# A change to a kernel

A Trainium2 kernel in raw Bass. Each change is traced through the code before it is run; then its result is given, and at the end why.

## The inputs

From the reference program:

~~~python
kernel_name = 'mk_metaformer_d1_conv_nchw256_r4_eb007f'
~~~

The reference program's inputs, by name, type and shape:

~~~text
x: float32 [2, 64, 16, 16]
L0_conv_w_qk: float32 [128, 64]
L0_conv_g_qk: float32 [128]
L0_conv_b_qk: float32 [128]
L0_conv_m_qk: float32 [128]
L0_conv_v_qk: float32 [128]
L0_conv_w_v: float32 [64, 64]
L0_conv_g_v: float32 [64]
L0_conv_b_v: float32 [64]
L0_conv_m_v: float32 [64]
L0_conv_v_v: float32 [64]
L0_conv_w_p: float32 [64, 64]
L0_conv_g_p: float32 [64]
L0_conv_b_p: float32 [64]
L0_conv_m_p: float32 [64]
L0_conv_v_p: float32 [64]
L0_ffn_Wr: float32 [64, 8]
L0_ffn_br: float32 [8]
L0_ffn_ln_g: float32 [8, 64]
L0_ffn_ln_b: float32 [8, 64]
L0_ffn_W1: float32 [8, 64, 256]
L0_ffn_b1: float32 [8, 256]
L0_ffn_W2: float32 [8, 256, 64]
L0_ffn_b2: float32 [8, 64]
~~~

## The kernel

This version passes the check below. Parts that the changes do not touch are left out, as marked.

~~~python
from contextlib import ExitStack
import numpy as np
import concourse.bass as bass
from concourse import mybir
F32 = mybir.dt.float32
F32R = mybir.dt.float32r
BF16 = mybir.dt.bfloat16
U32 = mybir.dt.uint32
ALU = mybir.AluOpType
ACT = mybir.ActivationFunctionType
AX = mybir.AxisListType
P = 128
B, C, N = 2, 64, 256
HEADS, HD = 8, 8
AREAS = 4
T = N // AREAS
HALVES = 2
NH = N // HALVES
AH = AREAS // HALVES
HP = HEADS // 2
E, HID = 8, 256
CH = E * HID // P
CE = HID // P
EP = E // 2
# ... lines 25 to 28 left out
MEAN_D = IDENT + P
HMASK = MEAN_D + 1
IOTA = HMASK + HEADS
QSCALE = IOTA + E
FOLD = QSCALE + 8
BMASK = FOLD + C
NCONST = BMASK + B
# ... lines 36 to 47 stand in the diff
def bias_col(p, k, i):
    return (p * CE + k) * 2 + i
def metaformer(nc, x_split, x_double, consts, params, wqkv, wproj, w1, w2, out):
    ctx = ExitStack()
    with ctx:
        def sb(name, shape, dt=F32):
            return ctx.enter_context(nc.sbuf_tensor(name, shape, dt))
        def sem(name):
            return ctx.enter_context(nc.semaphore(name))
        xs = sb("xs", [P, N + P + B])
        xd = sb("xd", [P, B, N])
# ... lines 59 to 65 stand in the diff
        w2s = sb("w2s", [P, CH, C])
        warm = sb("warm", [P, P], BF16)
        neghalf = sb("neghalf", [P, 4])
        xc = sb("xc", [P, N])
        sq = sb("sq", [P, N])
        vare = sb("vare", [P, HALVES, B])
        rstd = sb("rstd", [P, HALVES, B])
        xn = sb("xn", [P, N])
        ks = sb("ks", [P, N])
        qs = sb("qs", [P, N])
        kr = sb("kr", [P, N])
# ... lines 77 to 83 stand in the diff
        bnst0 = sb("bnst0", [P, 8])
        bnms = sb("bnms", [P, 4])
        bnst = sb("bnst", [P, 8])
        ptot = sb("ptot", [P, 1])
        cpt = sb("cpt", [P, 1])
        rowmax = sb("rowmax", [P, 2, HEADS])
        sdif = sb("sdif", [P, 2, HEADS, T])
        prob = sb("prob", [P, 2, HEADS * T])
        rsum = sb("rsum", [P, AREAS, HEADS])
        rz = sb("rz", [P, AREAS, HEADS])
# ... lines 94 to 97 left out
        xc2 = sb("xc2", [P, HALVES, B, NH])
        sq2 = sb("sq2", [P, HALVES, B, NH])
        var2 = sb("var2", [P, HALVES, 2, B])
        rstd2 = sb("rstd2", [P, HALVES, 2, B])
        xn2 = sb("xn2", [P, HALVES, B * NH])
        lgs = sb("lgs", [P, HALVES, B, E])
        lg = sb("lg", [P, HALVES, B, E])
        top = sb("top", [P, HALVES, B, 8])
        topi = sb("topi", [P, HALVES, B, 8], U32)
        dif = sb("dif", [P, HALVES, B])
# ... lines 108 to 120 stand in the diff
        XC = [bank[7], bank[6]]
        VARB = [bank[5], bank[4]]
        RB = [bank[3], bank[2]]
        QP = [bank[0], bank[4]]
# ... lines 125 to 163 stand in the diff
            sp.dma_start(xs[:, :], x_split).then_inc(l_xs, 16)
            sp.dma_start(par[:, :], params).then_inc(l_par, 16)
            sp.dma_start(wq[:, :, :], wqkv).then_inc(l_wq, 16)
            sp.dma_start(cst[:, :], consts).then_inc(l_cst, 16)
            sp.dma_start(wp[:, :], wproj).then_inc(l_wp, 16)
            sp.dma_start(w1s[:, :], w1).then_inc(l_w1, 16)
# ... lines 170 to 175 stand in the diff
        @block.gpsimd
        def _(pool):
# ... lines 178 to 184 stand in the diff
                pool.wait_ge(v_bn, 1)
                pool.tensor_tensor(bnr[:, :], bnv[:, :], neghalf[:, :], ALU.pow)\
                    .then_inc(g_bnr, 1)
            def norm1(f):
# ... lines 189 to 209 stand in the diff
                                   neghalf[:, 0:B], ALU.pow).then_inc(g_rstd2, 1)
            def k_masked(a):
                pool.wait_ge(l_cst, 16)
                pool.wait_ge(a_kaff, 1)
                pool.tensor_tensor(
# ... lines 215 to 247 stand in the diff
                act.wait_ge(g_warm, 1)
                act.activation(tiny[:, :], warm[:, 0:1], ACT.Exp)
            def squares1(f):
                act.wait_ge(p_xc, f + 1)
# ... lines 252 to 254 left out
            def k_out(f):
                act.wait_ge(p_k, f + 1)
                act.wait_ge(v_bn, 5)
                act.activation(ks[:, f * NH:(f + 1) * NH], KP[f][:, 0:NH], ACT.Copy, scale=bnst[:, 1:2])\
                    .then_inc(a_ks, 1)
            def q_out(f):
                act.wait_ge(p_q, f + 1)
                act.wait_ge(v_bn, 5)
                act.activation(qs[:, f * NH:(f + 1) * NH], QP[f][:, 0:NH], ACT.Copy, scale=bnst[:, 0:1])\
                    .then_inc(a_qs, 1)
            def k_shifted():
# ... lines 266 to 283 stand in the diff
                        a = AH * f + i
                        act.activation(vblk[rows, HP * a:HP * (a + 1), cols],
                                       VP[f][i * T:(i + 1) * T, 0:P].rearrange("p (a c) -> p a c", c=32)[:, :, cols],
                                       ACT.Copy).then_inc(a_v, 1)
            def exp(a):
                act.wait_ge(v_sub, a + 1)
                if a >= 2:
                    act.wait_ge(p_t, a - 1)
# ... lines 292 to 294 left out
            def turned(a):
                act.wait_ge(p_t, a + 1)
                if a >= 2:
                    act.wait_ge(p_o, a - 1)
                act.activation(probT[:, a % 2].rearrange("p h i -> p (h i)"), PT[a % 2][:, :],
                               ACT.Copy).then_inc(a_pt, 1)
            def inverse_sums(f):
                act.wait_ge(p_rz, f + 1)
                act.wait_ge(p_o, AH * (f + 1))
                act.activation(rzs[:, f, :], OT[f][:, AH * P:2 * AH * P], ACT.Copy,
                               scale=bnst[:, 2:3]).then_inc(a_rzs, 1)
# ... lines 306 to 312 stand in the diff
                    act.activation(wps[:, b].rearrange("p k o -> p (k o)"), MISC[:, 0:2 * P], ACT.Copy,
                                   scale=cst[:, BMASK + b:BMASK + b + 1]).then_inc(a_wps, 1)
            def squares2(f):
                act.wait_ge(p_xc2, f + 1)
                act.wait_ge(v_ptot, 2)
                act.activation(sq2[:, f].rearrange("p b n -> p (b n)"), XC2[f][:, 0:B * NH],
                               ACT.Square, bias=cpt[:, 0:1]).then_inc(a_sq2, 1)
            def tanh(f):
                act.wait_ge(v_top, 5 * f + 5)
# ... lines 322 to 337 stand in the diff
                               bias=cpt[:, 0:1]).then_inc(xc2_ready, 1)
            def gelu_table():
                act.activation(tiny[:, :], warm[:, 0:1], ACT.Gelu)
            exp_table()
            squares1(0)
# ... lines 343 to 349 stand in the diff
            v_blocks(0)
# ... lines 351 to 357 stand in the diff
            turned(1)
            inverse_sums(0)
            exp(2)
            squares2(0)
            centred2(0)
            turned(2)
            exp(3)
            turned(3)
            gelu_table()
            inverse_sums(1)
            tanh(0)
            gelu(0, 0)
            centred2(1)
            squares2(1)
            gelu(0, 1)
            gelu(0, 2)
            tanh(1)
            gelu(0, 3)
            gelu(1, 0)
            gelu(1, 1)
            gelu(1, 2)
            gelu(1, 3)
        @block.vector
        def _(dve):
            def bn_variance():
                dve.wait_ge(l_par, 16)
                dve.tensor_scalar(bnv[:, :], par[:, VAR:VAR + 4], EPS_BN, None, ALU.add).then_inc(v_bn, 1)
            def bn_scale():
                dve.wait_ge(g_bnr, 1)
# ... lines 387 to 401 left out
            def centred1(f):
                dve.wait_ge(p_xc, f + 1)
                if f == 0:
                    dve.wait_ge(a_sq, 1)
                dve.tensor_copy(xc[:, f * NH:(f + 1) * NH], XC[f][:, 0:NH]).then_inc(v_xc, 1)
            def variance1(f):
                dve.wait_ge(p_var, f + 1)
                dve.tensor_scalar(vare[:, f, :], VARB[f][:, 0:B], EPS_C, None, ALU.add)\
                    .then_inc(v_vare, 1)
            def normed1(f):
                dve.wait_ge(p_rb, f + 1)
                dve.wait_ge(v_xc, 2)
                dve.tensor_tensor(xn[:, f * NH:(f + 1) * NH], xc[:, f * NH:(f + 1) * NH],
                                  RB[f][:, 0:NH], ALU.mult).then_inc(v_xn, 1)
            def k_scaled(f):
                dve.wait_ge(a_ks, f + 1)
                dve.wait_ge(p_rb, f + 1)
                dve.tensor_tensor(kr[:, f * NH:(f + 1) * NH], ks[:, f * NH:(f + 1) * NH], RB[f][:, 0:NH],
                                  ALU.mult).then_inc(v_kr, 1)
            def q_scaled(f):
                dve.wait_ge(a_qs, f + 1)
                dve.wait_ge(p_rb, f + 1)
                dve.tensor_tensor(qr[:, f * NH:(f + 1) * NH], qs[:, f * NH:(f + 1) * NH], RB[f][:, 0:NH],
                                  ALU.mult).then_inc(v_qr, 1)
            def k_masked(a):
                dve.wait_ge(v_kr, a // AH + 1)
                dve.scalar_tensor_tensor(
                    out=kmask[:, a], in0=kr[:, None, a * T:(a + 1) * T].broadcast_to((P, HEADS, T)),
                    scalar=bnst[:, 5:6], in1=cst[:, HMASK:HMASK + HEADS, None].broadcast_to((P, HEADS, T)),
                    op0=ALU.add, op1=ALU.mult).then_inc(v_kmask, 1)
# ... lines 432 to 442 left out
            def prob_sum(a):
                dve.wait_ge(a_p, a + 1)
                dve.tensor_reduce(rsum[:, a, :], prob[:, a % 2, :].rearrange("p (h j) -> p h j", h=HEADS),
                                  AX.X, ALU.add).then_inc(v_sum, 1)
            def prob_inverse(f):
                areas = slice(AH * f, AH * (f + 1))
                dve.wait_ge(v_sum, AH * (f + 1))
                dve.reciprocal(rz[:, areas, :], rsum[:, areas, :]).then_inc(v_rz, 1)
            def prob_spread(f):
                areas = slice(AH * f, AH * (f + 1))
                dve.wait_ge(v_rz, f + 1)
                dve.tensor_copy(rzw[:, areas].rearrange("p a h r -> p (a h) r"),
                                rz[:, areas, :].rearrange("p a h -> p (a h)")[:, :, None]
                                .broadcast_to((P, AH * HEADS, P // HEADS))).then_inc(rzw_ready, 1)
            def normalise(f):
                dve.wait_ge(p_o, AH * (f + 1))
                dve.wait_ge(a_rzs, f + 1)
                dve.tensor_tensor(on[:, f].rearrange("p a b i -> p (a b i)"), OT[f][:, 0:AH * P],
                                  rzs[:, f, :], ALU.mult).then_inc(v_on, 1)
            def variance2(f):
                dve.wait_ge(p_var2, f + 1)
                dve.tensor_scalar(var2[:, f, 0, :], ROUT[f][:, AT[f]:AT[f] + B], 1.0 + EPS_T, EPS_T * EPS_T,
                                  ALU.mult, ALU.add).then_inc(v_var2, 1)
                dve.tensor_scalar(var2[:, f, 1, :], ROUT[f][:, AT[f]:AT[f] + B], EPS_T, None, ALU.add)\
                    .then_inc(v_var2, 1)
            def normed2(f):
                dve.wait_ge(p_rb2, f + 1)
                dve.wait_ge(xc2_ready, f + 1)
                dve.tensor_tensor(xn2[:, f, :], xc2[:, f].rearrange("p b n -> p (b n)"),
                                  XC2[f][:, 0:B * NH], ALU.mult).then_inc(v_xn2, 1)
            def router1(f):
                dve.wait_ge(p_lg, f + 1)
                dve.wait_ge(g_rstd2, 2 * f + 2)
                dve.tensor_tensor(lgs[:, f], ROUT[f][:, AT[f] + 64:AT[f] + 64 + B * E]
                                  .rearrange("p (b e) -> p b e", b=B),
                                  rstd2[:, f, 1, :, None].broadcast_to((P, B, E)), ALU.mult)\
                    .then_inc(v_lg, 1)
            def router2(f):
                dve.wait_ge(v_lg, 2 * f + 1)
                dve.tensor_tensor(lg[:, f], lgs[:, f], par[:, None, BR:BR + E].broadcast_to((P, B, E)),
                                  ALU.add).then_inc(v_lg, 1)
            def router3(f):
                dve.wait_ge(v_lg, 2 * f + 2)
                for b in range(B):
                    dve.max(top[:, f, b, :], lg[:, f, b, :]).then_inc(v_top, 1)
            def router4(f):
                dve.wait_ge(v_top, 5 * f + 2)
                for b in range(B):
                    dve.max_index(topi[:, f, b, :], top[:, f, b, :], lg[:, f, b, :]).then_inc(v_top, 1)
                dve.tensor_tensor(dif[:, f, :], top[:, f, :, 0], top[:, f, :, 1], ALU.subtract)\
                    .then_inc(v_top, 1)
            def router5(f):
                dve.wait_ge(v_top, 5 * f + 5)
                for i in range(2):
# ... lines 497 to 541 stand in the diff
                    .then_inc(v_ptot, 1)
                dve.tensor_copy(cpt[:, :], MISC[:, 386:387]).then_inc(v_ptot, 1)
            bn_variance()
            centred1(1)
# ... lines 546 to 568 left out
            prob_spread(0)
            score_max(2)
            score_sub(2)
            normalise(0)
# ... lines 573 to 582 stand in the diff
            router2(0)
# ... lines 584 to 629 stand in the diff
                pe.wait_ge(g_warm, 1)
                for _ in range(WARM):
                    fill(bank[0])
            def fill_later():
# ... lines 634 to 636 left out
                fill(bank[3])
            def centre1(f):
                pe.wait_ge(l_xs, 16)
                pe.matmul(XC[f][:, 0:NH], xs[:, CENTER:CENTER + P], xs[:, f * NH:(f + 1) * NH],
                          start=True, stop=True).then_inc(p_xc, 1)
            def var1_rows(f):
                pe.wait_ge(a_sq, f + 1)
                pe.matmul(VARB[f][:, 0:B], sq[:, f * NH:(f + 1) * NH], xs[:, MEAN_B:MEAN_B + B],
                          start=True, stop=True).then_inc(p_var, 1)
            def spread1(f):
                pe.wait_ge(l_cst, 16)
                pe.wait_ge(g_rstd, f + 1)
                for b in range(B):
                    mm = pe.matmul(RB[f][b * C:(b + 1) * C, 0:NH], rstd[:, f, b:b + 1].broadcast_to((P, C)),
                                   ident, start=True, stop=True)
                mm.then_inc(p_rb, 1)
            def project_k(f):
# ... lines 654 to 657 left out
                pe.matmul(KP[f][:, 0:NH], wq[:, 1, :], xc[:, f * NH:(f + 1) * NH], start=True, stop=True)\
                    .then_inc(p_k, 1)
            def project_q(f):
# ... lines 661 to 664 left out
                pe.matmul(QP[f][:, 0:NH], wq[:, 0, :], xc[:, f * NH:(f + 1) * NH], start=True, stop=True)\
                    .then_inc(p_q, 1)
            def project_v(f):
                pe.wait_ge(l_wq, 16)
                pe.wait_ge(v_xn, f + 1)
                pe.wait_ge(v_xc, 2)
                pe.wait_ge(a_sq, 2)
# ... lines 672 to 687 stand in the diff
                    pe.wait_ge(v_xn, a + 1)
                    pe.wait_ge(v_kr, a + 1)
                    pe.wait_ge(v_qr, a + 1)
                else:
                    pe.wait_ge(a_pt, a - 1)
                for h in range(HP):
                    mm = pe.transpose(PT[a % 2][:, h * P:(h + 1) * P], prob[:, a % 2, h * P:(h + 1) * P], ident)
                mm.then_inc(p_t, 1)
            def attend(a):
                f, i = a // AH, a % AH
                pe.wait_ge(a_pt, a + 1)
# ... lines 699 to 706 stand in the diff
                mm.then_inc(p_o, 1)
            def inverse_rows(f):
                pe.wait_ge(rzw_ready, f + 1)
# ... lines 710 to 716 stand in the diff
                mm.then_inc(p_rz, 1)
            def scale_wp():
                pe.wait_ge(wpr_ready, 1)
                pe.wait_ge(l_cst, 16)
                pe.wait_ge(a_v, 2 * AH)
                pe.matmul(MISC[:, 0:P], wpr[:, :], xs[0:C, None, CENTER:CENTER + C].broadcast_to((C, 2, C)),
                          start=True, stop=True)
                pe.matmul(MISC[:, P:2 * P], wpr[:, :], cst[0:C, None, FOLD:FOLD + C].broadcast_to((C, 2, C)),
                          start=True, stop=True).then_inc(p_wps, 1)
            def shift_of_v():
# ... lines 727 to 730 left out
                pe.matmul(MISC[:, 386:387], xs[:, CENTER:CENTER + P], bnst[:, 7:8], start=False, stop=True)\
                    .then_inc(p_pt, 1)
            def centre_residual(f):
# ... lines 734 to 736 left out
                else:
                    pe.wait_ge(a_v, 2 * AH * HALVES)
                pe.matmul(XC2[f][:, 0:B * NH], xs[:, CENTER:CENTER + P],
                          xd[:, :, f * NH:(f + 1) * NH], start=True, stop=False)
            def centre_projected(f):
                pe.wait_ge(a_wps, 2)
                pe.wait_ge(v_on, f + 1)
                for b in range(B):
                    mm = pe.matmul(XC2[f][:, b * NH:(b + 1) * NH], wps[:, b, 0, :], on[:, f, :, b, :],
                                   start=False, stop=(b == B - 1))
                mm.then_inc(p_xc2, 1)
            def var2_rows(f):
# ... lines 749 to 751 left out
                for b in range(B):
                    mm = pe.matmul(ROUT[f][:, AT[f] + b:AT[f] + b + 1], sq2[:, f, b, :], cst[:, MEAN_D:MEAN_D + 1],
                                   start=True, stop=True)
                mm.then_inc(p_var2, 1)
            def spread2(f):
                pe.wait_ge(g_rstd2, 2 * f + 1)
                pe.wait_ge(xc2_ready, f + 1)
                if f == 1:
                    pe.wait_ge(v_lg, 3)
                for b in range(B):
                    mm = pe.transpose(XC2[f][:, b * NH:(b + 1) * NH],
                                      rstd2[:, f, 0, b:b + 1].broadcast_to((P, P)), ident)
                mm.then_inc(p_rb2, 1)
            def logits(f):
                pe.wait_ge(xc2_ready, f + 1)
                pe.wait_ge(v_var2, 2 * f + 2)
                for b in range(B):
# ... lines 769 to 794 stand in the diff
                if n == 1:
                    pe.wait_ge(a_pt, AREAS)
                for k in range(CE):
# ... lines 798 to 844 stand in the diff
            fill(bank[2])
            var1_rows(0)
            var1_rows(1)
# ... lines 848 to 852 left out
            fill(bank[2])
            fill(bank[2])
            fill(bank[2])
            spread1(1)
            scores(0)
            scores(1)
            project_v(0)
# ... lines 860 to 878 stand in the diff
            turn(2)
            var2_rows(0)
            logits(0)
            spread2(0)
            turn(3)
            hidden(0, 0)
            attend(2)
            attend(3)
            inverse_rows(1)
# ... lines 888 to 919 stand in the diff
    first = np.zeros((P, P + B), np.float32)
    first[:, 0:P] = np.eye(P) - same / C
    first[:, P:P + B] = (row[:, None] // C == np.arange(B)) / C
    c = np.zeros((P, NCONST), np.float32)
# ... lines 924 to 930 stand in the diff
    c[:, BMASK:BMASK + B] = (row[:, None] // HD) % B == np.arange(B)
    return first, c
def kernel(**inputs):
    import concourse.bacc as bacc
    from concourse.bass_utils import run_bass_kernel_spmd
    a = {k.replace("L0_", ""): np.asarray(v) for k, v in inputs.items()}
    x = a["x"].reshape(B, C, N)
    split = lambda v: np.tile(v, 2)
    head = lambda v: np.repeat(v.reshape(HEADS, 1, HD), B, 1).reshape(P)
    par = np.zeros((P, NPAR), np.float32)
    for col, kind in ((GAMMA, "g"), (BETA, "b"), (MEAN, "m"), (VAR, "v")):
        qk = a[f"conv_{kind}_qk"]
        par[:, col] = split(qk[:C])
        par[:, col + 1] = split(qk[C:])
        par[:, col + 2] = head(a[f"conv_{kind}_v"])
# ... lines 946 to 954 stand in the diff
    wqkv = np.zeros((B, C, 3, P), np.float32)
    wv = np.zeros((B, C, HEADS, B, HD), np.float32)
    for b in range(B):
        wqkv[b, :, 0, b * C:(b + 1) * C] = a["conv_w_qk"][:C].T
# ... lines 959 to 964 stand in the diff
        "x_double": np.tile(x.transpose(1, 0, 2), (2, 1, 1)),
# ... lines 966 to 972 stand in the diff
    arrays = {k: np.ascontiguousarray(v) for k, v in arrays.items()}
    nc = bacc.Bacc("TRN2", target_bir_lowering=False, num_devices=1)
    aps = [nc.dram_tensor(k, v.shape, F32, kind="ExternalInput").ap() for k, v in arrays.items()]
    out = nc.dram_tensor("out", (P, N), F32, kind="ExternalOutput").ap()
    metaformer(nc, *aps, out)
    r = run_bass_kernel_spmd(nc, [arrays], core_ids=[0])
    got = np.asarray(r.results[0]["out"])
    return got.reshape(a["x"].shape)
~~~

## The check

Each version is built for the chip and then run in the instruction-level simulator with its race detector on. The run must end, and the outputs must be finite and agree with the reference within bounds. A version can fail by a data race, a semaphore race, a deadlock, NaN or inf, wrong values, a read of memory that it has not written, or a refusal by the build. The simulator fills memory that was never written with NaN and refuses most reads of bytes that still belong to an earlier tile.

## Change 1, to the kernel above

~~~diff
--- before.py
+++ after.py
@@ -36,12 +36,10 @@
 GAMMA, BETA, MEAN, VAR = 0, 4, 8, 12
 LNG = 16
 LNB = LNG + EP
-B2 = LNB + E
-B1 = B2 + EP
+B1 = LNB + EP
 BR = B1 + CH
 WR = BR + E
 NPAR = WR + E
-G_RING = 4
 WARM = 6
 def chunk(p, k, i):
     return (p + i * EP) * CE + k
@@ -59,7 +57,7 @@
         cst = sb("cst", [P, NCONST])
         par = sb("par", [P, NPAR])
         wq = sb("wq", [P, 3, P])
-        wp = sb("wp", [C, P])
+        wp = sb("wp", [C, P + C])
         wpr = sb("wpr", [C, P])
         wps = sb("wps", [P, B, 2, P])
         w1s = sb("w1s", [P, EP * HID])
@@ -77,7 +75,7 @@
         qr = sb("qr", [P, N])
         kaff = sb("kaff", [P, AH, T])
         kmask = sb("kmask", [P, AREAS, HEADS, T])
-        qblk = sb("qblk", [P, AREAS, B, T])
+        qaff = sb("qaff", [P, N])
         vblk = sb("vblk", [P, AREAS * HP, 32])
         bnv = sb("bnv", [P, 4])
         bnr = sb("bnr", [P, 4])
@@ -108,13 +106,12 @@
         th = sb("th", [P, HALVES, B])
         g12 = sb("g12", [P, HALVES, 2, B])
         eq = sb("eq", [P, HALVES, 2, B, E])
-        gate = sb("gate", [P, HALVES, B, E, C])
-        gateT = sb("gateT", [P, HALVES, EP, B * NH])
-        w1g = sb("w1g", [P, EP * HID])
-        cb = sb("cb", [P, CH])
-        hg = sb("hg", [P, G_RING, CE, 2, B * NH])
-        yg = sb("yg", [P, HALVES, EP, B * NH])
-        acc = sb("acc", [P, HALVES, 3, B * NH])
+        eqs = sb("eqs", [P, HALVES, 2, B, E])
+        gate = sb("gate", [P, HALVES, 2, B, E])
+        gsm = sb("gsm", [E, HALVES, B * NH])
+        gates = sb("gates", [P, HALVES, EP, 2, B * NH])
+        xe = sb("xe", [P, HALVES, EP, B * NH])
+        hg = sb("hg", [P, HALVES * EP, CE, 2, B * NH])
         res = sb("res", [P, HALVES, NH])
         tiny = sb("tiny", [P, 1])
         bank = [ctx.enter_context(nc.psum_tensor(f"bank{i}", [P, 512], F32)) for i in range(8)]
@@ -125,39 +122,37 @@
         KP = [bank[1], bank[5]]
         VP = [bank[7], bank[6]]
         S = [bank[0], bank[1]]
-        BIAS = bank[5][:, 0:CH]
         PT = [bank[3], bank[2]]
         OT = [bank[4], bank[5]]
         MISC = bank[7]
         XC2 = [bank[7], bank[6]]
         ROUT = [bank[4], bank[6]]
         AT = [0, 2 * P]
-        GATE = bank[7]
+        GATE = [bank[7], bank[7]]
         H = [[bank[0], bank[1]], [bank[2], bank[3]]]
-        Y = [bank[4], bank[5]]
-        FIN = [bank[6], bank[7]]
+        FIN = [bank[4], bank[5]]
         ident = cst[:, IDENT:IDENT + P]
         (l_xs, l_cst, l_par, l_wq, l_wp, l_xd, l_w1, l_w2) = (
             sem("l_" + n) for n in ("xs", "cst", "par", "wq", "wp", "xd", "w1", "w2"))
         stored = sem("stored")
-        (p_xc, p_var, p_rb, p_q, p_k, p_v, p_pt, p_s, p_t, p_o, p_rz, p_cb, p_wps, p_xc2, p_var2,
-         p_rb2, p_lg, p_gate, p_h, p_y, p_fin) = (sem("p_" + n) for n in (
-            "xc", "var", "rb", "q", "k", "v", "ptot", "s", "t", "o", "rz", "cb", "wps", "xc2",
-            "var2", "rb2", "lg", "gate", "h", "y", "fin"))
+        (p_xc, p_var, p_rb, p_q, p_k, p_v, p_pt, p_s, p_t, p_o, p_rz, p_wps, p_xc2, p_var2,
+         p_rb2, p_lg, p_gate, p_h, p_fin) = (sem("p_" + n) for n in (
+            "xc", "var", "rb", "q", "k", "v", "ptot", "s", "t", "o", "rz", "wps", "xc2",
+            "var2", "rb2", "lg", "gate", "h", "fin"))
         (a_sq, a_ks, a_qs, a_kaff, a_q, a_v, a_wps, a_p, a_pt, a_rzs, a_sq2, a_th, a_g) = (sem("a_" + n) for n in (
             "sq", "ks", "qs", "kaff", "q", "v", "wps", "prob", "probT", "rzs", "sq2", "tanh", "gelu"))
         (v_xc, v_vare, v_xn, v_bn, v_kr, v_qr, v_kmask, v_ptot, v_max, v_sub, v_sum, v_rz, v_on, v_var2,
-         v_xn2, v_lg, v_top, v_g12, v_eq, v_cb, v_yg, v_res) = (
+         v_xn2, v_lg, v_top, v_eq, v_eqs, v_gate, v_gsm, v_res) = (
             sem("v_" + n) for n in (
                 "xc", "vare", "xn", "bn", "kr", "qr", "kmask", "ptot", "max", "sub", "sum", "rz", "on",
-                "var2", "xn2", "lg", "top", "g12", "eq", "cb", "yg", "res"))
+                "var2", "xn2", "lg", "top", "eq", "eqs", "gate", "gsm", "res"))
         (xc2_ready, wpr_ready, rzw_ready) = (sem(n) for n in ("xc2_ready", "wpr_ready", "rzw_ready"))
-        gate_spread = [sem(f"gate_spread{i}") for i in range(2)]
-        pairs_added = [sem(f"pairs_added{f}") for f in range(HALVES)]
-        gate_turned = [sem(f"gate_turned{i}") for i in range(2)]
-        (g_warm, g_neg, g_zero, g_rstd, g_bnr, g_kmask, g_w1g, g_rstd2) = (
+        xe_ready = [sem(f"xe_ready{n}") for n in range(HALVES * EP)]
+        gate_landed = [sem(f"gate_landed{n}") for n in range(HALVES * EP)]
+        gated = [[sem(f"gated{n}_{k}") for k in range(CE)] for n in range(HALVES * EP)]
+        (g_warm, g_neg, g_zero, g_rstd, g_bnr, g_kmask, g_rstd2) = (
             sem("g_" + n) for n in (
-                "warm", "neg", "zero", "rstd", "bnr", "kmask", "w1g", "rstd2"))
+                "warm", "neg", "zero", "rstd", "bnr", "kmask", "rstd2"))
         block = ctx.enter_context(nc.Block())
         @block.sync
         def _(sp):
@@ -170,6 +165,13 @@
             sp.dma_start(xd[:, :, :], x_double).then_inc(l_xd, 16)
             sp.dma_start(w2s[:, :, :], w2).then_inc(l_w2, 16)
             for f in range(HALVES):
+                sp.wait_ge(v_gsm, f + 1)
+                for p in range(EP):
+                    for i in range(2):
+                        e = p + i * EP
+                        sp.dma_start(gates[:, f, p, i, :], gsm[e:e + 1, f, None, :].broadcast_to((1, P, B * NH)))\
+                            .then_inc(gate_landed[f * EP + p], 16)
+            for f in range(HALVES):
                 sp.wait_ge(v_res, f + 1)
                 sp.dma_start(out[:, f * NH:(f + 1) * NH], res[:, f, :]).then_inc(stored, 16)
             sp.wait_ge(stored, 16 * HALVES)
@@ -178,7 +180,6 @@
             def zeros():
                 pool.memset(warm[:, :], 0.0).then_inc(g_warm, 1)
                 pool.memset(neghalf[:, :], -0.5).then_inc(g_neg, 1)
-                pool.memset(qblk[:, :, :, :], 0.0).then_inc(g_zero, 1)
                 pool.memset(vblk[:, :, :], 0.0).then_inc(g_zero, 1)
             def bn_inverse():
                 pool.wait_ge(g_neg, 1)
@@ -189,21 +190,6 @@
                 pool.wait_ge(v_vare, f + 1)
                 pool.tensor_tensor(rstd[:, f], vare[:, f], neghalf[:, 0:B], ALU.pow)\
                     .then_inc(g_rstd, 1)
-            def w1_scaled(p):
-                if p == 0:
-                    pool.wait_ge(l_par, 16)
-                    pool.wait_ge(l_w1, 16)
-                cols = slice(p * HID, (p + 1) * HID)
-                pool.tensor_scalar(w1g[:, cols], w1s[:, cols], par[:, LNG + p:LNG + p + 1], 1.0,
-                                   ALU.mult, ALU.mult).then_inc(g_w1g, 1)
-            def gates_spread(f, i):
-                pool.wait_ge(v_eq, 4 * f + 4)
-                experts = slice(i * E // 2, (i + 1) * E // 2)
-                shape = (P, B, E // 2, C)
-                pool.tensor_tensor(gate[:, f, :, experts, :],
-                                   eq[:, f, 0, :, experts, None].broadcast_to(shape),
-                                   eq[:, f, 1, :, experts, None].broadcast_to(shape), ALU.add)\
-                    .then_inc(gate_spread[i], 1)
             def norm2(f, i):
                 pool.wait_ge(v_var2, 2 * f + i + 1)
                 pool.tensor_tensor(rstd2[:, f, i], var2[:, f, i],
@@ -215,33 +201,33 @@
                     kmask[:, a], kaff[:, None, a - AH, :].broadcast_to((P, HEADS, T)),
                     cst[:, HMASK:HMASK + HEADS, None].broadcast_to((P, HEADS, T)), ALU.mult)\
                     .then_inc(g_kmask, 1)
-            def added(f, i):
-                pool.wait_ge(v_yg, f * EP + i + 2)
-                if i > 0:
-                    pool.wait_ge(pairs_added[f], i)
-                pool.tensor_tensor(acc[:, f, i, :], acc[:, f, i - 1, :] if i else yg[:, f, 0, :], yg[:, f, i + 1, :],
-                                  ALU.add).then_inc(pairs_added[f], 1)
+            def expert_input(f, p):
+                pool.wait_ge(v_xn2, f + 1)
+                pool.tensor_scalar(xe[:, f, p, :], xn2[:, f, :], par[:, LNG + p:LNG + p + 1],
+                                   par[:, LNB + p:LNB + p + 1], ALU.mult, ALU.add)\
+                    .then_inc(xe_ready[f * EP + p], 1)
+            def hidden_gated(f, p, k):
+                n = f * EP + p
+                pool.wait_ge(gate_landed[n], 32)
+                pool.wait_ge(a_g, 2 * CE * n + 2 * (k + 1))
+                pool.tensor_tensor(hg[:, n, k], hg[:, n, k], gates[:, f, p], ALU.mult).then_inc(gated[n][k], 1)
             zeros()
             bn_inverse()
             norm1(0)
             norm1(1)
-            w1_scaled(0)
-            w1_scaled(1)
             k_masked(2)
             k_masked(3)
-            w1_scaled(2)
-            w1_scaled(3)
             norm2(0, 0)
             norm2(0, 1)
-            gates_spread(0, 0)
-            gates_spread(0, 1)
             norm2(1, 0)
             norm2(1, 1)
-            gates_spread(1, 0)
-            gates_spread(1, 1)
-            added(0, 0)
-            added(0, 1)
-            added(0, 2)
+            hidden_gated(0, 0, 1)
+            hidden_gated(0, 1, 1)
+            hidden_gated(0, 2, 1)
+            hidden_gated(0, 3, 1)
+            hidden_gated(1, 0, 1)
+            hidden_gated(1, 1, 1)
+            hidden_gated(1, 2, 1)
         @block.scalar
         def _(act):
             def exp_table():
@@ -266,18 +252,13 @@
                 act.wait_ge(v_kr, 2)
                 act.activation(kaff[:, :, :].rearrange("p a j -> p (a j)"), kr[:, NH:2 * NH], ACT.Identity,
                                bias=bnst[:, 5:6]).then_inc(a_kaff, 1)
-            def q_blocks(f):
+            def q_shifted(f):
                 act.wait_ge(v_qr, f + 1)
-                act.wait_ge(g_zero, 2)
-                for b in range(B):
-                    rows = slice(b * C, (b + 1) * C)
-                    act.activation(qblk[rows, AH * f:AH * (f + 1), b, :],
-                                   qr[rows, f * NH:(f + 1) * NH].rearrange("p (a i) -> p a i", a=AH),
-                                   ACT.Identity, bias=bnst[rows, 4:5])\
-                        .then_inc(a_q, 1)
+                act.activation(qaff[:, f * NH:(f + 1) * NH], qr[:, f * NH:(f + 1) * NH],
+                               ACT.Identity, bias=bnst[:, 4:5]).then_inc(a_q, 1)
             def v_blocks(f):
                 act.wait_ge(p_v, f + 1)
-                act.wait_ge(g_zero, 2)
+                act.wait_ge(g_zero, 1)
                 for i in range(AH):
                     for h in range(2):
                         rows, cols = slice(h * T, (h + 1) * T), slice(16 * h, 16 * h + 16)
@@ -306,7 +287,7 @@
             def projection_scale():
                 act.wait_ge(l_wp, 16)
                 act.wait_ge(v_bn, 5)
-                act.activation(wpr[:, :], wp[:, :], ACT.Copy, scale=bnst[0:C, 3:4]).then_inc(wpr_ready, 1)
+                act.activation(wpr[:, :], wp[:, 0:P], ACT.Copy, scale=bnst[0:C, 3:4]).then_inc(wpr_ready, 1)
             def scaled_wp():
                 act.wait_ge(p_wps, 1)
                 for b in range(B):
@@ -322,16 +303,12 @@
                 act.activation(th[:, f, :], dif[:, f, :], ACT.Tanh, scale=0.5).then_inc(a_th, 1)
             def gelu(f, p):
                 n = f * EP + p
-                if n == 0:
-                    act.wait_ge(v_cb, 1)
-                if n >= G_RING:
-                    act.wait_ge(p_y, n - G_RING + 1)
                 act.wait_ge(p_h, n + 1)
                 for k in range(CE):
                     for i in range(2):
                         c = bias_col(p, k, i)
-                        act.activation(hg[:, n % G_RING, k, i, :], H[n % 2][i][:, k * B * NH:(k + 1) * B * NH],
-                                       ACT.Gelu, bias=cb[:, c:c + 1]).then_inc(a_g, 1)
+                        act.activation(hg[:, n, k, i, :], H[n % 2][i][:, k * B * NH:(k + 1) * B * NH],
+                                       ACT.Gelu, bias=par[:, B1 + c:B1 + c + 1]).then_inc(a_g, 1)
             def centred2(f):
                 act.wait_ge(p_xc2, f + 1)
                 act.activation(xc2[:, f].rearrange("p b n -> p (b n)"), XC2[f][:, 0:B * NH], ACT.Identity,
@@ -343,7 +320,7 @@
             squares1(1)
             k_out(0)
             q_out(0)
-            q_blocks(0)
+            q_shifted(0)
             k_out(1)
             q_out(1)
             projection_scale()
@@ -351,7 +328,7 @@
             scaled_wp()
             exp(0)
             k_shifted()
-            q_blocks(1)
+            q_shifted(1)
             v_blocks(1)
             exp(1)
             turned(0)
@@ -497,45 +474,35 @@
                     dve.tensor_tensor(eq[:, f, i], cst[:, None, IOTA:IOTA + E].broadcast_to((P, B, E)),
                                       topi[:, f, :, i:i + 1].broadcast_to((P, B, E)), ALU.is_equal)\
                         .then_inc(v_eq, 1)
-            def gates1(f):
+            def gate_parts(f):
+                dve.wait_ge(v_eq, 2 * f + 2)
+                dve.tensor_tensor(eqs[:, f, 0], eq[:, f, 0], eq[:, f, 1], ALU.add).then_inc(v_eqs, 1)
+                dve.tensor_tensor(eqs[:, f, 1], eq[:, f, 0], eq[:, f, 1], ALU.subtract).then_inc(v_eqs, 1)
+            def gates_made(f):
                 dve.wait_ge(a_th, f + 1)
-                dve.tensor_scalar(g12[:, f, 0, :], th[:, f, :], 0.5, 0.5, ALU.mult, ALU.add)\
-                    .then_inc(v_g12, 1)
-                dve.tensor_scalar(g12[:, f, 1, :], th[:, f, :], -0.5, 0.5, ALU.mult, ALU.add)\
-                    .then_inc(v_g12, 1)
-            def gates2(f):
-                dve.wait_ge(v_g12, 2 * f + 2)
-                for i in range(2):
-                    dve.wait_ge(v_eq, 4 * f + 2)
-                    dve.tensor_tensor(eq[:, f, i], eq[:, f, i],
-                                      g12[:, f, i, :, None].broadcast_to((P, B, E)), ALU.mult)\
-                        .then_inc(v_eq, 1)
-            def gates_turned(f, i):
-                dve.wait_ge(p_gate, 2 * f + i + 1)
-                dve.tensor_copy(gateT[:, f, 2 * i:2 * i + 2, :].rearrange("p e n -> p (e n)"),
-                                GATE[:, :]).then_inc(gate_turned[i], 1)
-            def mix(f, p):
+                dve.wait_ge(v_eqs, 2 * f + 2)
+                for b in range(B):
+                    dve.scalar_tensor_tensor(out=gate[:, f, 0, b, :], in0=eqs[:, f, 1, b, :], scalar=th[:, f, b:b + 1],
+                                             in1=eqs[:, f, 0, b, :], op0=ALU.mult, op1=ALU.add)\
+                        .then_inc(v_gate, 1)
+            def gates_turned(f):
+                dve.wait_ge(p_gate, f + 1)
+                dve.tensor_scalar(gsm[:, f, :], GATE[f][0:E, 0:B * NH], 0.5, None, ALU.mult).then_inc(v_gsm, 1)
+            def expert_input(f, p):
+                dve.wait_ge(v_xn2, f + 1)
+                dve.tensor_scalar(xe[:, f, p, :], xn2[:, f, :], par[:, LNG + p:LNG + p + 1],
+                                  par[:, LNB + p:LNB + p + 1], ALU.mult, ALU.add)\
+                    .then_inc(xe_ready[f * EP + p], 1)
+            def hidden_gated(f, p, k):
                 n = f * EP + p
-                dve.wait_ge(p_y, n + 1)
-                dve.wait_ge(gate_turned[p // 2], f + 1)
-                dve.scalar_tensor_tensor(out=yg[:, f, p, :], in0=Y[n % 2][:, 0:B * NH],
-                                         scalar=par[:, B2 + p:B2 + p + 1],
-                                         in1=gateT[:, f, p, :], op0=ALU.add, op1=ALU.mult)\
-                    .then_inc(v_yg, 1)
-            def added(f, i):
-                dve.wait_ge(v_yg, f * EP + i + 2)
-                if i > 0:
-                    dve.wait_ge(pairs_added[f], i)
-                dve.tensor_tensor(acc[:, f, i, :], acc[:, f, i - 1, :] if i else yg[:, f, 0, :], yg[:, f, i + 1, :],
-                                  ALU.add).then_inc(pairs_added[f], 1)
+                dve.wait_ge(gate_landed[n], 32)
+                dve.wait_ge(a_g, 2 * CE * n + 2 * (k + 1))
+                dve.tensor_tensor(hg[:, n, k], hg[:, n, k], gates[:, f, p], ALU.mult).then_inc(gated[n][k], 1)
             def result(f):
-                dve.wait_ge(p_fin, 1 + 2 * f)
+                dve.wait_ge(p_fin, f + 1)
                 dve.scalar_tensor_tensor(out=res[:, f, :], in0=FIN[f][:, 0:NH], scalar=ptot[:, 0:1],
                                          in1=xs[:, f * NH:(f + 1) * NH], op0=ALU.add, op1=ALU.add)\
                     .then_inc(v_res, 1)
-            def bias_sum():
-                dve.wait_ge(p_cb, 1)
-                dve.tensor_tensor(cb[:, :], BIAS, par[:, B1:B1 + CH], ALU.add).then_inc(v_cb, 1)
             def projected_shift():
                 dve.wait_ge(p_pt, 1)
                 dve.tensor_scalar(ptot[:, :], MISC[:, 384:385], bnst[:, 7:8], None, ALU.add)\
@@ -573,10 +540,13 @@
             score_max(3)
             score_sub(3)
             variance2(0)
-            bias_sum()
             prob_sum(2)
             router1(0)
             normed2(0)
+            expert_input(0, 0)
+            expert_input(0, 1)
+            expert_input(0, 2)
+            expert_input(0, 3)
             prob_sum(3)
             prob_inverse(1)
             prob_spread(1)
@@ -584,46 +554,37 @@
             router3(0)
             router4(0)
             router5(0)
-            gates1(0)
-            gates2(0)
+            gate_parts(0)
+            gates_made(0)
+            gates_turned(0)
             normalise(1)
             variance2(1)
             router1(1)
             normed2(1)
+            expert_input(1, 0)
+            expert_input(1, 1)
+            expert_input(1, 2)
+            expert_input(1, 3)
             router2(1)
             router3(1)
             router4(1)
             router5(1)
-            gates_turned(0, 0)
-            mix(0, 0)
-            gates1(1)
-            gates2(1)
-            gates_turned(0, 1)
-            mix(0, 1)
-            mix(0, 2)
-            gates_turned(1, 0)
-            mix(0, 3)
-            gates_turned(1, 1)
-            mix(1, 0)
-            mix(1, 1)
-            added(1, 0)
-            mix(1, 2)
-            added(1, 1)
-            mix(1, 3)
+            gate_parts(1)
+            hidden_gated(0, 0, 0)
+            gates_made(1)
+            gates_turned(1)
+            hidden_gated(0, 1, 0)
+            hidden_gated(0, 2, 0)
+            hidden_gated(0, 3, 0)
+            hidden_gated(1, 0, 0)
+            hidden_gated(1, 1, 0)
+            hidden_gated(1, 2, 0)
+            hidden_gated(1, 3, 0)
+            hidden_gated(1, 3, 1)
             result(0)
             result(1)
         @block.tensor
         def _(pe):
-            def expert_bias(c):
-                if c == 0:
-                    pe.wait_ge(l_w1, 16)
-                    pe.wait_ge(l_par, 16)
-                    pe.wait_ge(a_ks, 2)
-                p = c // CE
-                mm = pe.matmul(BIAS[:, 2 * c:2 * c + 2], w1s[:, c * P:(c + 1) * P],
-                               par[:, LNB + 2 * p:LNB + 2 * p + 2], start=True, stop=True)
-                if c == EP * CE - 1:
-                    mm.then_inc(p_cb, 1)
             def fill(scratch):
                 pe.matmul(scratch[:, :], warm[:, :], warm[:, 0:1].broadcast_to((P, 512)), start=True, stop=True)
             def warm_up():
@@ -672,16 +633,17 @@
                 pe.matmul(VP[f][:, 0:P], xn[:, f * NH:(f + 1) * NH], wq[:, 2, :], start=True, stop=True)\
                     .then_inc(p_v, 1)
             def scores(a):
+                pe.wait_ge(a_q, a // AH + 1)
                 if a < 2:
-                    pe.wait_ge(a_q, B)
                     pe.wait_ge(v_kmask, a + 1)
                 else:
-                    pe.wait_ge(a_q, 2 * B)
                     pe.wait_ge(v_sub, a - 1)
                     pe.wait_ge(g_kmask, a - 1)
-                pe.matmul(S[a % 2][:, :], qblk[:, a].rearrange("p b i -> p (b i)"),
-                          kmask[:, a].rearrange("p h j -> p (h j)"), start=True, stop=True)\
-                    .then_inc(p_s, 1)
+                for b in range(B):
+                    rows = slice(b * C, (b + 1) * C)
+                    mm = pe.matmul(S[a % 2][rows, :], qaff[rows, a * T:(a + 1) * T],
+                                   kmask[rows, a].rearrange("p h j -> p (h j)"), start=True, stop=True)
+                mm.then_inc(p_s, 1)
             def turn(a):
                 pe.wait_ge(a_p, a + 1)
                 if a < 2:
@@ -699,8 +661,6 @@
                 pe.wait_ge(a_v, 2 * AH * (f + 1))
                 if a == 0:
                     pe.wait_ge(a_qs, 2)
-                if a == AH:
-                    pe.wait_ge(v_cb, 1)
                 for h in range(HP):
                     mm = pe.matmul(OT[f][32 * h:32 * h + 32, i * P:(i + 1) * P], vblk[:, a * HP + h, :],
                                    probT[:, a % 2, h, :], start=True, stop=True)
@@ -710,7 +670,7 @@
                 if f == 0:
                     pe.wait_ge(a_qs, 2)
                 else:
-                    pe.wait_ge(v_cb, 1)
+                    pe.wait_ge(a_ks, 2)
                 for i in range(AH):
                     mm = pe.transpose(OT[f][:, (AH + i) * P:(AH + i + 1) * P],
                                       rzw[:, AH * f + i].rearrange("p h r -> p (h r)"), ident)
@@ -769,26 +729,20 @@
                     mm = pe.matmul(ROUT[f][:, AT[f] + 64 + b * E:AT[f] + 64 + (b + 1) * E], xc2[:, f, b, :],
                                    par[:, WR:WR + E], start=True, stop=True)
                 mm.then_inc(p_lg, 1)
-            def gate_rows(f, i):
-                pe.wait_ge(gate_spread[i], f + 1)
-                if f == 0 and i == 0:
+            def gate_rows(f):
+                pe.wait_ge(v_gate, 2 * f + 2)
+                if f == 0:
                     pe.wait_ge(v_xn2, 1)
-                elif i == 0:
-                    pe.wait_ge(gate_turned[1], f)
                 else:
-                    pe.wait_ge(gate_turned[0], f + 1)
-                for p in range(2 * i, 2 * i + 2):
-                    for b in range(B):
-                        mm = pe.transpose(GATE[:, ((p % 2) * B + b) * NH:((p % 2) * B + b + 1) * NH],
-                                          gate[:, f, b, 2 * p:2 * p + 2, :].rearrange("p e c -> p (e c)"), ident)
+                    pe.wait_ge(v_gsm, 1)
+                for b in range(B):
+                    mm = pe.transpose(GATE[f][0:E, b * NH:(b + 1) * NH], gate[:, f, 0, b, :], ident)
                 mm.then_inc(p_gate, 1)
             def hidden(f, p):
                 n = f * EP + p
-                if f == 0:
-                    pe.wait_ge(g_w1g, p + 1)
-                if p == 0:
-                    pe.wait_ge(v_xn2, f + 1)
+                pe.wait_ge(xe_ready[n], 1)
                 if n == 0:
+                    pe.wait_ge(l_w1, 16)
                     pe.wait_ge(v_sub, AREAS)
                 if n >= 2:
                     pe.wait_ge(a_g, 2 * CE * (n - 1))
@@ -798,47 +752,34 @@
                     for i in range(2):
                         rows = slice(i * C, (i + 1) * C)
                         c = (p * CE + k) * P
-                        mm = pe.matmul(H[n % 2][i][:, k * B * NH:(k + 1) * B * NH], w1g[rows, c:c + P],
-                                       xn2[rows, f, :], start=True, stop=True)
+                        mm = pe.matmul(H[n % 2][i][:, k * B * NH:(k + 1) * B * NH], w1s[rows, c:c + P],
+                                       xe[rows, f, p, :], start=True, stop=True)
                 mm.then_inc(p_h, 1)
             def expert_out(f, p):
                 n = f * EP + p
                 if n == 0:
                     pe.wait_ge(l_w2, 16)
+                for k in range(CE):
+                    pe.wait_ge(gated[n][k], 1)
+                    for i in range(2):
+                        for b in range(B):
+                            mm = pe.matmul(FIN[f][b * C:(b + 1) * C, 0:NH], w2s[:, chunk(p, k, i), :],
+                                           hg[:, n, k, i, b * NH:(b + 1) * NH], start=False,
+                                           stop=(p == EP - 1 and k == CE - 1 and i == 1))
+                if p == EP - 1:
+                    mm.then_inc(p_fin, 1)
+            def projected_rows(f):
+                pe.wait_ge(v_on, f + 1)
+                if f == 0:
                     pe.wait_ge(v_lg, 1)
-                elif n == 1:
-                    pe.wait_ge(v_on, 2)
-                else:
-                    pe.wait_ge(v_yg, n - 1)
-                for k in range(CE):
-                    pe.wait_ge(a_g, 2 * CE * n + 2 * (k + 1))
-                    for i in range(2):
-                        mm = pe.matmul(Y[n % 2][i * C:(i + 1) * C, 0:B * NH], w2s[:, chunk(p, k, i), :],
-                                       hg[:, n % G_RING, k, i, :], start=(k == 0), stop=(k == CE - 1))
-                mm.then_inc(p_y, 1)
-            def projected_rows(f):
-                if f == 0:
-                    pe.wait_ge(v_xn2, 2)
-                    pe.wait_ge(v_lg, 3)
-                else:
-                    pe.wait_ge(gate_turned[1], 2)
                 for b in range(B):
                     pe.matmul(FIN[f][b * C:(b + 1) * C, 0:NH], wps[:, b, 1, 0:C], on[:, f, :, b, :],
                               start=True, stop=False)
-            def sum_rows(f, i):
-                if f == 0:
-                    pe.wait_ge(pairs_added[f], EP - 1)
-                    pairs = acc[:, f, EP - 2, :]
-                elif i == 0:
-                    pe.wait_ge(pairs_added[f], EP - 2)
-                    pairs = acc[:, f, EP - 3, :]
-                else:
-                    pe.wait_ge(v_yg, EP * (f + 1))
-                    pairs = yg[:, f, EP - 1, :]
-                for b in range(B):
-                    mm = pe.matmul(FIN[f][b * C:(b + 1) * C, 0:NH], cst[:, FOLD:FOLD + C],
-                                   pairs[:, b * NH:(b + 1) * NH], start=False, stop=(i == 1))
-                mm.then_inc(p_fin, 1)
+            def shift_rows(f):
+                pe.wait_ge(v_gsm, f + 1)
+                for b in range(B):
+                    pe.matmul(FIN[f][b * C:(b + 1) * C, 0:NH], wp[0:E, P:P + C], gsm[:, f, b * NH:(b + 1) * NH],
+                              start=False, stop=False)
             warm_up()
             centre1(0)
             centre1(1)
@@ -860,19 +801,13 @@
             project_v(1)
             scale_wp()
             fill_later()
-            for c in range(0, 3):
-                expert_bias(c)
             shift_of_v()
             turn(0)
             scores(2)
-            for c in range(3, 5):
-                expert_bias(c)
             scores(3)
             centre_residual(0)
             turn(1)
             attend(0)
-            for c in range(5, EP * CE):
-                expert_bias(c)
             attend(1)
             inverse_rows(0)
             centre_projected(0)
@@ -888,32 +823,29 @@
             centre_residual(1)
             hidden(0, 1)
             centre_projected(1)
+            projected_rows(0)
             expert_out(0, 0)
             var2_rows(1)
             hidden(0, 2)
             logits(1)
             spread2(1)
             expert_out(0, 1)
-            gate_rows(0, 0)
-            gate_rows(0, 1)
+            gate_rows(0)
             hidden(0, 3)
             expert_out(0, 2)
             hidden(1, 0)
+            shift_rows(0)
             expert_out(0, 3)
-            gate_rows(1, 0)
-            gate_rows(1, 1)
+            gate_rows(1)
             hidden(1, 1)
+            projected_rows(1)
             expert_out(1, 0)
             hidden(1, 2)
             expert_out(1, 1)
-            projected_rows(0)
-            sum_rows(0, 1)
-            projected_rows(1)
             hidden(1, 3)
             expert_out(1, 2)
+            shift_rows(1)
             expert_out(1, 3)
-            sum_rows(1, 0)
-            sum_rows(1, 1)
 def shape_constants():
     row = np.arange(P)
     same = row[:, None] // C == row[None, :] // C
@@ -924,7 +856,7 @@
     c[:, IDENT:IDENT + P] = np.eye(P)
     c[:, MEAN_D] = 1.0 / P
     c[:, HMASK:HMASK + HEADS] = (row[:, None] % C) // HD == np.arange(HEADS)
-    c[:, IOTA:IOTA + E] = np.arange(E).reshape(2, EP).T.reshape(E)
+    c[:, IOTA:IOTA + E] = np.arange(E)
     c[:, QSCALE:QSCALE + 8] = 1.0
     c[:, [QSCALE, QSCALE + 4]] = HD ** -0.5
     c[:, FOLD:FOLD + C] = row[:, None] % C == np.arange(C)
@@ -946,9 +878,7 @@
         par[:, col + 3] = split(a[f"conv_{kind}_p"])
     pairs = lambda v: v.reshape(2, EP, *v.shape[1:])
     par[:, LNG:LNG + EP] = pairs(a["ffn_ln_g"]).transpose(0, 2, 1).reshape(P, EP)
-    for i in range(2):
-        par[i * C:(i + 1) * C, LNB + i:LNB + E:2] = pairs(a["ffn_ln_b"])[i].T
-    par[:, B2:B2 + EP] = pairs(a["ffn_b2"]).transpose(0, 2, 1).reshape(P, EP)
+    par[:, LNB:LNB + EP] = pairs(a["ffn_ln_b"]).transpose(0, 2, 1).reshape(P, EP)
     par[:, B1:B1 + CH] = pairs(a["ffn_b1"]).reshape(2, EP, CE, P).transpose(3, 1, 2, 0).reshape(P, CH)
     par[:, BR:BR + E] = a["ffn_br"]
     par[:C, WR:WR + E] = a["ffn_Wr"]
@@ -959,6 +889,9 @@
         wqkv[b, :, 1, b * C:(b + 1) * C] = a["conv_w_qk"][C:].T
         wv[b, :, :, b, :] = a["conv_w_v"].T.reshape(C, HEADS, HD)
     wqkv[:, :, 2, :] = wv.reshape(B, C, P)
+    wproj = np.zeros((C, P + C), np.float32)
+    wproj[:, :P] = np.repeat(a["conv_w_p"].reshape(C, HEADS, 1, HD), B, 2).reshape(C, P)
+    wproj[:E, P:] = a["ffn_b2"]
     first, rest = shape_constants()
     arrays = {
         "x_split": np.concatenate([x.reshape(P, N), first], 1),
@@ -966,7 +899,7 @@
         "consts": rest,
         "params": par,
         "wqkv": wqkv.reshape(P, 3, P),
-        "wproj": np.repeat(a["conv_w_p"].reshape(C, HEADS, 1, HD), B, 2).reshape(C, P),
+        "wproj": wproj,
         "w1": pairs(a["ffn_W1"]).transpose(0, 2, 1, 3).reshape(P, EP * HID),
         "w2": a["ffn_W2"].reshape(CH, P, C).transpose(1, 0, 2),
     }
~~~

### Trace

1. Hunks in order.
- Constants: B2 is dropped, LNB takes EP columns, and G_RING is gone.
- Buffers: `wp` grows to [C, P+C]; `qaff` replaces `qblk`; `eqs`, small `gate`, `gsm`, `gates` and `xe` are added; `hg` has 8 slots; `gateT`, `w1g`, `cb`, `yg`, `acc` are removed.
- PSUM: FIN moves to banks 4 and 5, GATE is bank 7 twice, BIAS and Y are gone.
- Semaphores: `v_eqs`, `v_gate`, `v_gsm`, `xe_ready`, `gate_landed`, `gated` are added.
- sync: 16 broadcast DMAs `gsm` to `gates`, after `v_gsm`.
- gpsimd: one zero memset, and `hidden_gated(.., 1)` seven times.
- scalar: `q_shifted`; gelu bias comes from `par`; the ring wait goes.
- vector: gate_parts, gates_made, gates_turned, expert_input and hidden_gated, with a new call order.
- tensor: scores in two halves, new gate_rows, expert_out into FIN, shift_rows, and a new call order.
- Host: IOTA natural, b2 inside wproj.

2. Space. `hg` is 8*2*2*256*4 = 32 KiB, `gates` is 2*4*2*256*4 = 16 KiB, `xe` is 8 KiB. Removed: old `hg` 16, `gateT` 8, `yg` 8, `acc` 6, old `gate` 8 and `w1g` 4 KiB, plus `qblk`. Net growth is a few KiB, so no sum is needed. Semaphores come to roughly 105, under the 256 on the core, of which some are reserved.

3. Parameter columns. LNB has EP columns, and `par[:, LNB:LNB + EP]` fills them through the same transpose as LNG. B1 = LNB + EP follows, and gelu reads `par[:, B1 + c:B1 + c + 1]`. Consistent.

4. Gate arithmetic. eqs0 = eq0+eq1 and eqs1 = eq0-eq1; gate = eqs1*th + eqs0; gates_turned multiplies by 0.5. The top expert gets 0.5+0.5*th and the second 0.5-0.5*th, as in the removed g12 lines. IOTA is arange, so position e is expert e, and the DMA takes `e = p + i * EP`, which matches `pairs`. Values agree.

5. Scores. Does the split matmul collide? b=0 reads rows 0:64 and writes partitions 0:64; b=1 reads 64:128 and writes 64:128. Same bank, different quadrants. The Trainium skill's PSUM page reports the collision between row tiles for one bank × quadrant, though it also quotes the vendor's broader per-bank caution. The measured condition is not met here; a small residual risk remains. The count of `a_q` is now one per half, and `pe.wait_ge(a_q, a // AH + 1)` asks 1 for a=0,1 and 2 for a=2,3. That agrees.

6. vblk zeroing. `g_zero` now reaches 1 only, and v_blocks waits for 1. Closed.

7. FIN[0] is bank 4, shared with OT[0] and ROUT[0]. projected_rows(0) waits `v_on` 1 (normalise(0), itself behind `a_rzs` 1) and `v_lg` 1, router1(0)'s read of ROUT[0]; variance2(0) is an earlier DVE instruction, and logits(0) waits `v_var2` 2, so its read is complete too. FIN[1] in bank 5 waits `v_on` 2. start=True is given once per b, in disjoint quadrants, before the start=False matmuls. Accumulation is sound.

8. DMA of gates. The source is one partition with a step-0 dim of 128, and a source may repeat. Two DMAs share `gate_landed[n]`, and the reader waits for 32, the full sum, so partial counts cannot satisfy it. The source is (1,128,256) and the destination (128,256); whether the builder accepts the differing rank is not settled by any page.

9. Now the cross-engine order, since a waiting engine holds everything behind it. The DVE order printed is `router5(0)`, `gate_parts(0)`, `gates_made(0)`, `gates_turned(0)`, `normalise(1)`, `variance2(1)`. gates_turned(0) holds `dve.wait_ge(p_gate, f + 1)`, that is p_gate >= 1. Who increments it? Only `mm.then_inc(p_gate, 1)` in gate_rows.

10. The PE order: `centre_residual(1)`, `hidden(0, 1)`, `centre_projected(1)`, `projected_rows(0)`, `expert_out(0, 0)`, `var2_rows(1)`, `hidden(0, 2)`, `logits(1)`, `spread2(1)`, `expert_out(0, 1)`, `gate_rows(0)`. Can PE reach gate_rows(0) without DVE passing gates_turned(0)? centre_projected(1) has `pe.wait_ge(v_on, f + 1)`, so v_on >= 2. `v_on` is raised once per normalise: normalise(0) gives 1, normalise(1) gives 2. normalise(1) stands behind gates_turned(0) on the DVE. So DVE waits for p_gate 1, PE waits for v_on 2, and each increment lies behind the other's wait. This closes a cycle.

11. Is there another source of v_on? ACT, Pool and SP carry no such increment. DVE lines left out stand before normalise(0) in program order, and the visible second normalise is at the printed place. The removed code had `gates_turned(0, 0)` after `router5(1)`, so it did not hold normalise(1).

12. A second cycle, independent of the first. expert_out(0,0) has `pe.wait_ge(gated[n][k], 1)` with n=0, k=0. That is raised by DVE hidden_gated(0,0,0), after `dve.wait_ge(gate_landed[n], 32)`. The landing DMAs follow `sp.wait_ge(v_gsm, f + 1)`, raised by gates_turned(0), which needs p_gate 1 from gate_rows(0). gate_rows(0) comes after expert_out(0,0) on PE. PE would wait on itself even if normalise(1) were earlier.

13. Does anything earlier fail? hidden(0,0) waits `xe_ready[0]`, raised by expert_input(0,0), placed after normed2(0) and ahead of gates_turned(0). spread2(0), needed by normed2(0), comes before hidden(0,0). PE reaches `centre_projected(1)`, and the DVE reaches gates_turned(0) once tanh(0) is done. ACT tanh(0) waits v_top 5, which router4(0) provides. ACT gelu(0,0) and gelu(0,1) can finish, but centred2(1) waits p_xc2 2, also stuck behind PE.

14. Weighing. The two cycles are certain on every schedule, since each lies in fixed queue order with no alternative increment. The row-tile caution and the DMA rank question are only possibilities. The forecast is that the run stops with PE at v_on 2 and DVE at p_gate 1.

Verdict before the run: it deadlocks (chance of passing: 3 in 100).

### Result

The version deadlocked.

~~~text
DeadlockException: Deadlock detected!
simulate(): machine quiescent with 17 timeline(s) still parked — deadlock:
  Core 0: PE waits for DVE, DVE waits for PE.
  Core 0: PE is stuck at I-634 (Matmult, kernel.py:705): v_on (Sem153) is 1 and must be >= 2. DVE I-382 (TensorTensor, kernel.py:437) would add 1, but comes 2 instructions after I-379, where DVE is stuck.
  Core 0: DVE is stuck at I-379 (TensorScalarPtr, kernel.py:490): p_gate (Sem125) is 0 and must be >= 1. PE I-683 (Matmult, kernel.py:739) would add 1, but comes 38 instructions after I-634, where PE is stuck; 1 more instruction would add to it.
  Core 0: SP is stuck at I-61 (DMACopy, kernel.py:172): v_gsm (Sem161) is 0 and must be >= 1. DVE I-379 (TensorScalarPtr, kernel.py:490) would add 1, but DVE is stuck at it; 1 more instruction would add to it.
  Core 0: PL is stuck at I-106 (TensorTensor, kernel.py:195): v_var2 (Sem154) is 2 and must be >= 3.
~~~

## Trying a fix

Steps 9 to 11 found this: `v_on` 1 of 2 at I-634 against `p_gate` 0 at I-379. Step 12's second cycle, and the same slip at `gate_rows(1)` behind `expert_out(0, 1)`, need mending too. PE call order alone can cure all three.

~~~diff
--- before.py
+++ after.py
@@ -823,13 +823,14 @@
             centre_residual(1)
             hidden(0, 1)
+            gate_rows(0)
             centre_projected(1)
             projected_rows(0)
-            expert_out(0, 0)
             var2_rows(1)
             hidden(0, 2)
             logits(1)
             spread2(1)
+            expert_out(0, 0)
+            gate_rows(1)
             expert_out(0, 1)
-            gate_rows(0)
             hidden(0, 3)
             expert_out(0, 2)
@@ -837,5 +838,4 @@
             shift_rows(0)
             expert_out(0, 3)
-            gate_rows(1)
             hidden(1, 1)
             projected_rows(1)
~~~

`gate_rows(0)` now needs only `tanh(0)` and `normed2(0)`, and releases `normalise(1)`. `expert_out(0, 0)` follows `spread2(1)`, so DVE and Pool can reach their gating. `gate_rows(1)` needs `tanh(1)`, which needs `hidden(0, 2)`, already issued; it then releases `hidden_gated(0, 1, 0)`. Bank 7 stays guarded by `v_xn2` and `v_gsm`. No count or buffer changes. The remaining risk is a value or race fault in the gate path, which never ran to the end. Chance of passing: 87 in 100.

The patched version passed the check.

The run confirms that the reordered PE calls cure the fault, though no hunk was tested alone and the patched version was not run on a chip. Against "needs only `tanh(0)` and `normed2(0)`": `gates_made(0)` also waits for `v_eqs` 2 from `gate_parts(0)`. The patch gives up issuing `centre_projected(1)` ahead of the gate turn. DVE's `normalise(1)` ahead of `gates_turned(0)` would also break the first cycle.

## Why change 1 failed

The rule comes from the code and the message: each queue meets its waits in program order, so an increment behind a wait that is never met never comes. Before the change `expert_out` waited for ACT's `a_g`, and the gate was applied later, in `mix`. A chip would hang too (not run): the Trainium skill's page on debugging hangs names an unsatisfiable set of semaphore waits as a cause.

The trace in hindsight. Step 10 decided it, with step 9. Step 13 is false in "gelu(0,0) and gelu(0,1) can finish": ACT runs `gelu(0, 0)`, `centred2(1)`, `squares2(1)`, `gelu(0, 1)`, so `gelu(0, 1)` is stuck behind `centred2(1)`. Step 12's second cycle is real in the code; the patched version lacks it because `gate_rows(0)` precedes `expert_out(0, 0)`. The first run got past building and the patched version passed, so step 8's doubt about the builder and the DMA rank is settled. Step 5's row-tile caution is not settled for a chip.

To carry over. When calls are reordered or waits are added on in-order queues, list for each blocking wait the call that makes its increment and everything ahead of that call on its own queue, then look for a loop. Repeat after finding one, since each half's gate path here closed its own cycle.
